# A fourth accumulation bank for the first aggregation layer, with per-layer bank and flush tables and a shared PSUM bank in the middle projection

A Trainium2 kernel in raw Bass, reviewed for correctness before it was run.

## The reference

~~~python
import numpy as np
import jax
import jax.numpy as jnp
def _softmax(x, axis=-1):
    return jax.nn.softmax(x, axis=axis)
def _gelu(x):
    return jax.nn.gelu(x, approximate=True)
def _silu(x):
    return jax.nn.silu(x)
def _sigmoid(x):
    return jax.nn.sigmoid(x)
def _layernorm(x, axis=-1, eps=1e-05):
    m = jnp.mean(x, axis=axis, keepdims=True)
    v = jnp.var(x, axis=axis, keepdims=True)
    return (x - m) / jnp.sqrt(v + eps)
def _scatter_add(tgt, idx, src, axis=0):
    return tgt.at[idx].add(src)
def _segment_sum(src, seg, n):
    return jax.ops.segment_sum(src, seg, n)
kernel_name = 'mk_gnn_ffn_d1_gnn_r8_c108a9'
def setup_inputs(seed: int=0):
    np.random.seed(seed)
    _w = jnp.asarray
    def _rec_inputs():
        import jax
        import jax.numpy as jnp
        _gk = jax.random.key(seed)
        x = -0.0003713 + 1 * jax.random.normal(jax.random.fold_in(_gk, 1), (6250, 256), jnp.float32)
        _s = jax.random.randint(jax.random.fold_in(_gk, 2), (100000,), 0, 6250, jnp.int32)
        _d = jax.random.randint(jax.random.fold_in(_gk, 3), (100000,), 0, 6250, jnp.int32)
        _loop = jnp.arange(6250, dtype=jnp.int32)
        src = jnp.concatenate([_s, _d, _loop])
        dst = jnp.concatenate([_d, _s, _loop])
        _o = jnp.argsort(dst, stable=True)
        src = src[_o]
        dst = dst[_o]
        return (x, src, dst)
    x, src, dst = _rec_inputs()
    def _L0_gnn_setup():
        import jax, jax.numpy as jnp
        import numpy as np
        ALPHA = 0.2
        LN_EPS = 1e-05
        def _gat_layer(x, src, dst, W, b, a, g, beta, N, concat):
            h = x @ W.T + b
            d = W.shape[0]
            s_src = h @ a[:d]
            s_dst = h @ a[d:]
            score = s_src[src] + s_dst[dst]
            e = jnp.exp(-jax.nn.leaky_relu(score, ALPHA))
            h_prime = jax.ops.segment_sum(e[:, None] * h[dst], src, num_segments=N)
            mu = jnp.mean(h_prime, axis=-1, keepdims=True)
            var = jnp.var(h_prime, axis=-1, keepdims=True)
            h_prime = (h_prime - mu) * jax.lax.rsqrt(var + LN_EPS) * g + beta
            return jax.nn.elu(h_prime) if concat else h_prime
        key = jax.random.key(seed)
        ks = jax.random.split(key, 13)
        N, E, F, D, H = (6250, 100000, 256, 64, 8)
        S = 0.02
        inp = {'embeds': jax.random.normal(ks[0], (N, F), dtype=jnp.float32), 'W_heads': jax.random.normal(ks[1], (H, D, F), dtype=jnp.float32) * S, 'b_heads': jax.random.normal(ks[2], (H, D), dtype=jnp.float32) * S, 'a_heads': jax.random.normal(ks[3], (H, 2 * D), dtype=jnp.float32) * S, 'g_heads': jnp.ones((H, D), dtype=jnp.float32), 'beta_heads': jnp.zeros((H, D), dtype=jnp.float32), 'W_out': jax.random.normal(ks[4], (F, D * H), dtype=jnp.float32) * S, 'b_out': jax.random.normal(ks[5], (F,), dtype=jnp.float32) * S, 'a_out': jax.random.normal(ks[6], (2 * F,), dtype=jnp.float32) * S, 'g_out': jnp.ones((F,), dtype=jnp.float32), 'beta_out': jnp.zeros((F,), dtype=jnp.float32), 'edge_index': jax.random.randint(ks[7], (2, E), 0, N, dtype=jnp.int32)}
        return inp
    _L0_gnn_all = _L0_gnn_setup()
    _L0_gnn_in = {k: v for k, v in _L0_gnn_all.items() if k in ('W_heads', 'b_heads', 'a_heads', 'g_heads', 'beta_heads', 'W_out', 'b_out', 'a_out', 'g_out', 'beta_out')}
    del _L0_gnn_all
    def _L0_ffn_setup():
        import jax, jax.numpy as jnp
        import numpy as np
        NUM_EXPERTS = 8
        TOP_K = 2
        B, S, D = (8, 1024, 256)
        def _moe(tokens, router_w, w1, b1, w2, b2):
            N = tokens.shape[0]
            E = router_w.shape[0]
            logits = tokens.astype(jnp.float32) @ router_w.astype(jnp.float32).T
            probs = jax.nn.softmax(logits, axis=-1)
            rw, re = jax.lax.top_k(probs, TOP_K)
            if TOP_K > 1:
                rw = rw / jnp.maximum(rw.sum(-1, keepdims=True), 1e-12)
            rw = rw.astype(tokens.dtype)
            combine = jnp.zeros((N, E), tokens.dtype).at[jnp.arange(N)[:, None], re].set(rw)
            out = tokens
            for e in range(E):
                h = jax.nn.gelu(tokens @ w1[e] + b1[e], approximate=False)
                y = h @ w2[e] + b2[e]
                out = out + combine[:, e:e + 1] * y
            return out
        key = jax.random.key(seed)
        ks = jax.random.split(key, 4)
        scale = 1.0 / np.sqrt(D).astype(np.float32)
        return {'input_embeddings': jax.random.normal(ks[0], (B, S, D), jnp.float32), 'router_w': jax.random.normal(ks[1], (NUM_EXPERTS, D), jnp.float32) * scale, 'w1': jax.random.normal(ks[2], (NUM_EXPERTS, D, D), jnp.float32) * scale, 'b1': jnp.zeros((NUM_EXPERTS, D), jnp.float32), 'w2': jax.random.normal(ks[3], (NUM_EXPERTS, D, D), jnp.float32) * scale, 'b2': jnp.zeros((NUM_EXPERTS, D), jnp.float32)}
    _L0_ffn_all = _L0_ffn_setup()
    _L0_ffn_in = {k: v for k, v in _L0_ffn_all.items() if k in ('router_w', 'w1', 'b1', 'w2', 'b2')}
    del _L0_ffn_all
    return {'x': x, 'src': src, 'dst': dst, 'L0_gnn_W_heads': _L0_gnn_in['W_heads'], 'L0_gnn_b_heads': _L0_gnn_in['b_heads'], 'L0_gnn_a_heads': _L0_gnn_in['a_heads'], 'L0_gnn_g_heads': _L0_gnn_in['g_heads'], 'L0_gnn_beta_heads': _L0_gnn_in['beta_heads'], 'L0_gnn_W_out': _L0_gnn_in['W_out'], 'L0_gnn_b_out': _L0_gnn_in['b_out'], 'L0_gnn_a_out': _L0_gnn_in['a_out'], 'L0_gnn_g_out': _L0_gnn_in['g_out'], 'L0_gnn_beta_out': _L0_gnn_in['beta_out'], 'L0_ffn_router_w': _L0_ffn_in['router_w'], 'L0_ffn_w1': _L0_ffn_in['w1'], 'L0_ffn_b1': _L0_ffn_in['b1'], 'L0_ffn_w2': _L0_ffn_in['w2'], 'L0_ffn_b2': _L0_ffn_in['b2']}
def reference(x, src, dst, L0_gnn_W_heads, L0_gnn_b_heads, L0_gnn_a_heads, L0_gnn_g_heads, L0_gnn_beta_heads, L0_gnn_W_out, L0_gnn_b_out, L0_gnn_a_out, L0_gnn_g_out, L0_gnn_beta_out, L0_ffn_router_w, L0_ffn_w1, L0_ffn_b1, L0_ffn_w2, L0_ffn_b2):
    import jax
    import jax.numpy as jnp
    def _L0_gnn_ref(embeds, W_heads, b_heads, a_heads, g_heads, beta_heads, W_out, b_out, a_out, g_out, beta_out, edge_index):
        import jax, jax.numpy as jnp
        import numpy as np
        ALPHA = 0.2
        LN_EPS = 1e-05
        def _gat_layer(x, src, dst, W, b, a, g, beta, N, concat):
            h = x @ W.T + b
            d = W.shape[0]
            s_src = h @ a[:d]
            s_dst = h @ a[d:]
            score = s_src[src] + s_dst[dst]
            e = jnp.exp(-jax.nn.leaky_relu(score, ALPHA))
            h_prime = jax.ops.segment_sum(e[:, None] * h[dst], src, num_segments=N)
            mu = jnp.mean(h_prime, axis=-1, keepdims=True)
            var = jnp.var(h_prime, axis=-1, keepdims=True)
            h_prime = (h_prime - mu) * jax.lax.rsqrt(var + LN_EPS) * g + beta
            return jax.nn.elu(h_prime) if concat else h_prime
        N = embeds.shape[0]
        src, dst = (edge_index[0], edge_index[1])
        H = W_heads.shape[0]
        heads = [_gat_layer(embeds, src, dst, W_heads[i], b_heads[i], a_heads[i], g_heads[i], beta_heads[i], N, concat=True) for i in range(H)]
        x = jnp.concatenate(heads, axis=1)
        out = _gat_layer(x, src, dst, W_out, b_out, a_out, g_out, beta_out, N, concat=False)
        return jax.nn.elu(out)
    def _L0_ffn_ref(input_embeddings, router_w, w1, b1, w2, b2):
        import jax, jax.numpy as jnp
        import numpy as np
        NUM_EXPERTS = 8
        TOP_K = 2
        B, S, D = (8, 1024, 256)
        def _moe(tokens, router_w, w1, b1, w2, b2):
            N = tokens.shape[0]
            E = router_w.shape[0]
            logits = tokens.astype(jnp.float32) @ router_w.astype(jnp.float32).T
            probs = jax.nn.softmax(logits, axis=-1)
            rw, re = jax.lax.top_k(probs, TOP_K)
            if TOP_K > 1:
                rw = rw / jnp.maximum(rw.sum(-1, keepdims=True), 1e-12)
            rw = rw.astype(tokens.dtype)
            combine = jnp.zeros((N, E), tokens.dtype).at[jnp.arange(N)[:, None], re].set(rw)
            out = tokens
            for e in range(E):
                h = jax.nn.gelu(tokens @ w1[e] + b1[e], approximate=False)
                y = h @ w2[e] + b2[e]
                out = out + combine[:, e:e + 1] * y
            return out
        b, s, d = input_embeddings.shape
        tokens = input_embeddings.reshape(b * s, d)
        return _moe(tokens, router_w, w1, b1, w2, b2).reshape(b, s, d)
    edge_index = jnp.stack([src, dst])
    x = x + _L0_gnn_ref(_layernorm(x, axis=-1), L0_gnn_W_heads, L0_gnn_b_heads, L0_gnn_a_heads, L0_gnn_g_heads, L0_gnn_beta_heads, L0_gnn_W_out, L0_gnn_b_out, L0_gnn_a_out, L0_gnn_g_out, L0_gnn_beta_out, edge_index)
    x = x + _L0_ffn_ref(_layernorm(x, axis=-1)[None], L0_ffn_router_w, L0_ffn_w1, L0_ffn_b1, L0_ffn_w2, L0_ffn_b2)[0]
    return x
_drawn_inputs = setup_inputs
def setup_inputs(seed=0):
    import zlib
    import numpy as np
    out = dict(_drawn_inputs(seed))
    spreads = {'L0_gnn_g_heads': (1.0, 0.2),
     'L0_gnn_beta_heads': (0.0, 0.1),
     'L0_gnn_g_out': (1.0, 0.2),
     'L0_gnn_beta_out': (0.0, 0.1),
     'L0_ffn_b1': (0.0, 0.381),
     'L0_ffn_b2': (0.0, 0.1)}
    factors = {}
    for name, (base, spread) in spreads.items():
        noise = np.random.default_rng([zlib.crc32(name.encode()), seed]).standard_normal(out[name].shape)
        drawn = base * np.exp(spread * noise) if base else spread * noise
        out[name] = jnp.asarray(drawn.astype(out[name].dtype))
    for name, factor in factors.items():
        out[name] = (out[name] * factor).astype(out[name].dtype)
    return out
~~~

## The kernel before

This version passed the check below.

Parts that the change does not touch are left out, as marked.

~~~python
import concourse.bass as bass
from concourse import mybir
from contextlib import ExitStack
FP32 = mybir.dt.float32
BF16 = mybir.dt.bfloat16
FP16 = mybir.dt.float16
I32 = mybir.dt.int32
U16 = mybir.dt.uint16
U32 = mybir.dt.uint32
ALU = mybir.AluOpType
ACT = mybir.ActivationFunctionType
AX = mybir.AxisListType
P = 128
NODES = 6250
FEAT = 256
HEADS = 8
HDIM = 64
HD = HEADS * HDIM
EDGES = 206250
EXPERTS = 8
LN_EPS = 1e-5
SLOPE = 0.2
NB = max(n for n in range(1, P + 1) if NODES % n == 0)
BLOCKS = NODES // NB
CHUNK_BLOCKS = 10
CHUNKS = BLOCKS // CHUNK_BLOCKS
assert CHUNKS * CHUNK_BLOCKS == BLOCKS and CHUNK_BLOCKS % 2 == 0 and BLOCKS % 2 == 0 and BLOCKS <= 64
EP = max(p for p in range(1, P + 1) if EDGES % p == 0)
ECOLS = EDGES // EP
PARTS = 6
PCOLS = ECOLS // PARTS
assert PARTS * PCOLS == ECOLS
PART_TILES = (EP * PCOLS + 2 * (P - 1) * BLOCKS) // P
GROUP = 4
RUN = 2
PER = GROUP // RUN
assert PER * RUN == GROUP
MOST_RUNS = (EDGES + RUN * P * BLOCKS) // (RUN * P)
MOST_TILES = MOST_RUNS * RUN
LANE_GROUPS = 2
STEPS = -(-MOST_TILES // (GROUP * LANE_GROUPS)) * GROUP * LANE_GROUPS
COLS = -(-STEPS // P) * P
RUNS = STEPS // RUN
GROUPS = STEPS // GROUP
LANE_RING = 2
LANE_CHUNKS = GROUPS // LANE_GROUPS
assert LANE_CHUNKS * LANE_GROUPS == GROUPS
PIECES = 3
SCORE_AHEAD = 3
ENTRIES = GROUPS + SCORE_AHEAD
DST_LOW = 1024
MAGIC = 1.5 * 2.0 ** 23
RUN_SHIFT = (RUN * P).bit_length() - 1
assert 1 << RUN_SHIFT == RUN * P
SUM_BANKS = 3
NOWHERES = SUM_BANKS - 1
NOWHERE = 100000.0
NO_NODE = 1000.0
EXP_SET = "natural_log_exp_and_others"
ROW1 = HD + HEADS
ROW2 = FEAT + 4
class Chain:
    def __init__(self, eng, sem, base=0):
        self.eng, self.sem, self.base, self.n = eng, sem, base, 0
    def mark(self, ins):
        ins.then_inc(self.sem, 1)
        self.n += 1
    def wait(self):
        self.eng.wait_ge(self.sem, self.base + self.n)
def hold(eng, sem, value, scratch):
    eng.wait_ge(sem, value)
# ... lines 72 to 76 left out
class Stage:
    def __init__(self, nc, ctx, sems, name):
        self.nc, self.ctx, self.sems, self.name = nc, ctx, sems, name
    def sb(self, name, shape, dt=FP32):
        return self.ctx.enter_context(self.nc.sbuf_tensor(f"{self.name}_{name}", shape, dt))
    def ps(self, name, shape, dt=FP32):
        return self.ctx.enter_context(self.nc.psum_tensor(f"{self.name}_{name}", shape, dt))
    def sem(self, name):
        return self.sems.enter_context(self.nc.semaphore(f"{self.name}_{name}"))
    def block(self):
        return self.ctx.enter_context(self.nc.Block())
def constants(nc, ctx, sems):
# ... lines 89 to 110 left out
def project_heads(nc, sems, k, x, w_heads, b_heads, a_heads, table1, s_src1):
    with ExitStack() as ctx:
# ... lines 113 to 140 left out
        VEC = 3
# ... lines 142 to 147 left out
        def _(sp):
# ... lines 149 to 164 left out
            def chunk(c):
                last = isinstance(c, int)
                for b in range(CHUNK_BLOCKS):
                    sp.wait_ge(rows_made, c * CHUNK_BLOCKS + b + 1)
                    first = c * (CHUNK_BLOCKS * NB) + b * NB
                    at = slice(first, first + NB) if last else bass.ds(first, NB)
                    sp.dma_start(table1[at, :], rows[0:NB, b % 2, :]).then_inc(stored[b % 2], 16)
            both(sp, chunk)
            for half in range(2):
# ... lines 174 to 221 left out
        def _(act):
            act.wait_ge(w_turned, 1)
            for f in range(FEAT // P):
                nc.scalar.activation(w_t[:, f, :], ps_h[:, f, :], ACT.Copy).then_inc(w_kept, 1)
            act.wait_ge(wa_made, 1)
            for f in range(FEAT // P):
                nc.scalar.activation(wa[:, f, :], ps_s[:, f, 0:2 * HEADS], ACT.Copy)
            nc.scalar.activation(ba_row[:, :], ps_t[:, 0, 0:2 * HEADS], ACT.Copy).then_inc(wa_kept, 1)
            def chunk(c):
                act.wait_ge(is_centred, c + 1)
# ... lines 232 to 243 left out
        def _(pe):
# ... lines 245 to 258 left out
            ins.then_inc(wa_made, 1)
            pe.wait_ge(w_kept, FEAT // P)
            pe.wait_ge(wa_kept, 1)
            def chunk(c):
                pe.wait_ge(is_normed, c + 1)
                def turn(b):
                    for f in range(FEAT // P):
                        ins = nc.tensor.transpose(ps_t[:, b % 2, f * NB:(f + 1) * NB], normed[0:NB, b, f * P:(f + 1) * P],
# ... lines 267 to 284 left out
def sort_edges(nc, sems, k, src, dst, node_of, local_of, step_info, first_row, lane_rows):
    with ExitStack() as ctx:
        st = Stage(nc, ctx, sems, "sort")
        RANKS = 4
# ... lines 289 to 335 left out
        SLOTS = 5
        COLUMNS = 25
        assert PCOLS % COLUMNS == 0 and COLUMNS % SLOTS == 0
        SCALED = (1, 3, 4)
        PER_TURN, SCALED_PART = COLUMNS // SLOTS * len(SCALED), PCOLS // SLOTS * len(SCALED)
# ... lines 341 to 345 left out
        TB = -(-PART_TILES // P)
# ... lines 347 to 349 left out
        QUARTER = COLS // 4
        def later(row, rows, dt):
            at = member_all[:, row * 2 * COLS:(row + rows) * 2 * COLS]
            return at.bitcast(dt).rearrange("p (r s) -> p r s", r=rows)
# ... lines 354 to 377 left out
        def _(pool):
# ... lines 379 to 382 left out
            nc.gpsimd.memset(far[:, :], 0.0).then_inc(s["zeroed"], 1)
            nc.gpsimd.memset(run_each[:, :], float(RUN)).then_inc(s["zeroed"], 1)
            nc.gpsimd.memset(start[:, :], 0.0)
            nc.gpsimd.memset(done[:, :], 0.0)
# ... lines 387 to 409 left out
        def _(dve):
# ... lines 411 to 435 left out
            for part in range(PARTS):
# ... lines 437 to 475 left out
                for b in range(BLOCKS):
                    turn = b + part * BLOCKS
                    dve.wait_ge(s["ranked"], turn + 1)
                    dve.wait_ge(s["rank_used"], turn + RANKS)
                    nc.vector.copy_predicated(place[:, part, :], member[:, b * PCOLS:(b + 1) * PCOLS].bitcast(U16),
                                              ps_r[b % RANKS][0:EP, 0:PCOLS]).then_inc(s["rank_used"], 1)
# ... lines 482 to 514 left out
            for part in range(PARTS):
# ... lines 516 to 541 left out
                if part:
                    dve.wait_ge(s["packed_turned"], part * TB)
                nc.vector.scalar_tensor_tensor(packed[:, :], high_sb[:, :], float(DST_LOW), ps_a[:, part % 2, 0:PART_TILES],
                                               ALU.mult, ALU.add).then_inc(s["packed_made"], 1)
                nc.vector.tensor_scalar(reached[:, :], count_tiles[:, 0:PART_TILES], first_tile[:, part:part + 1], None,
                                        ALU.is_ge).then_inc(s["reach_made"], 1)
                dve.wait_ge(s["step_known"], part + 1)
                for t in range(TB):
                    n = part * TB + t
                    w = min(P, PART_TILES - t * P)
                    seq.mark(nc.vector.tensor_scalar(step_of[0:w, n:n + 1], ps_d[0:w, part % 2, t:t + 1], k["iota_p"][0:w, :],
                                                     float(t * P), ALU.add, ALU.add))
                seq.wait()
            dve.wait_ge(s["step_made"], 1)
# ... lines 556 to 566 left out
            seq.mark(nc.vector.tensor_scalar(part2_i[:, :], final_i[:, :], DST_LOW - 1, None, ALU.bitwise_and))
            seq.wait()
            seq.mark(nc.vector.tensor_scalar(count_tiles[:, :], part_i[:, :], -1.0, 0.0, ALU.add, ALU.max))
            seq.wait()
            seq.mark(nc.vector.scalar_tensor_tensor(node_of[:, :], count_tiles[:, :], float(DST_LOW), part2_i[:, :],
                                                    ALU.mult, ALU.add))
            seq.wait()
            seq.mark(nc.vector.tensor_scalar(part2_i[:, :], final_i[:, :], 10, P - 1, ALU.logical_shift_right, ALU.bitwise_and))
            seq.mark(nc.vector.tensor_scalar(count_tiles[:, :], part_i[:, :], 0.0, NO_NODE, ALU.is_equal, ALU.mult))
            seq.wait()
            nc.vector.tensor_tensor(local_of[:, :], count_tiles[:, :], part2_i[:, :], ALU.add).then_inc(s["local_made"], 1)
            dve.wait_ge(s["block_known"], 4)
            dve.wait_ge(s["local_made"], 1)
            blocks = block_row[:, 1:RUNS + 1]
            last, here, turn = flags[:, 0, 0:RUNS], flags[:, 1, 0:RUNS], bank_row[:, :]
            for_flush = step_info[32:33, 0:2 * RUNS].rearrange("p (g k r) -> p g k r", k=2, r=PER)
            def for_pe(row, k, first):
                every = step_info[row:row + 1, :].rearrange("p (e k r) -> p e k r", k=3, r=PER)
                return every[:, first:first + GROUPS, k, :]
            def by_group(row):
                return row.rearrange("p (g r) -> p g r", r=PER)
            def bank_of(block, *infos):
                seq.mark(nc.vector.tensor_scalar(turn, block, -(SUM_BANKS - 1) / 2.0, 1.0 / SUM_BANKS, ALU.add, ALU.mult))
                seq.wait()
                seq.mark(nc.vector.tensor_scalar(turn, turn, MAGIC, None, ALU.add))
                seq.wait()
                seq.mark(nc.vector.tensor_scalar(turn, turn, -MAGIC, -float(SUM_BANKS), ALU.add, ALU.mult))
                seq.wait()
                seq.mark(nc.vector.tensor_tensor(turn, turn, block, ALU.add))
                seq.wait()
                for info in infos:
                    seq.mark(nc.vector.tensor_scalar(info, by_group(turn), 512.0, None, ALU.mult))
            seq.mark(nc.vector.tensor_tensor(last, blocks, block_row[:, 2:RUNS + 2], ALU.not_equal))
            seq.mark(nc.vector.tensor_copy(for_pe(96, 2, 0), by_group(blocks)))
            bank_of(blocks, for_pe(0, 0, SCORE_AHEAD), for_pe(96, 0, SCORE_AHEAD))
            seq.mark(nc.vector.tensor_scalar(here, blocks, 1.0, None, ALU.add))
            seq.wait()
            bank_of(here, for_pe(0, 1, SCORE_AHEAD), for_pe(96, 1, SCORE_AHEAD))
            seq.wait()
            seq.mark(nc.vector.scalar_tensor_tensor(here, blocks, -1.0, last, ALU.add, ALU.add))
            seq.wait()
            bank_of(here, for_flush[:, :, 0, :])
            dve.wait_ge(s["shaped"], 2)
            seq.mark(nc.vector.tensor_tensor(here, blocks, nowhere, ALU.subtract))
            seq.wait()
            seq.mark(nc.vector.tensor_tensor(here, here, last, ALU.mult))
            seq.wait()
            seq.mark(nc.vector.tensor_tensor(for_flush[:, :, 1, :], by_group(here), by_group(nowhere), ALU.add))
        @block.scalar
        def _(act):
            nc.scalar.activation(block_row[:, :], k["iota"][0:1, 0:1].to_broadcast([1, RUNS + 2]), ACT.Copy, bias=-1.0)\
                .then_inc(s["row_cleared"], 1)
            for part in range(PARTS):
                act.wait_ge(s["numbered"], part + 1)
                nc.scalar.activation(total[:, :], ps_d[:, 0, 0:PCOLS], ACT.Copy).then_inc(s["totals_out"], 1)
            act.wait_ge(s["step_made"], 1)
            act.wait_ge(s["row_cleared"], 1)
            ids = step_info[0:1, :].rearrange("p (e k r) -> p e k r", k=3, r=PER)
            EACH = QUARTER // GROUP
            for q in range(4):
                last_steps = (ps_c, ps_d)[q // 2][:, q % 2, 0:QUARTER].rearrange("p (g r j) -> p g r j", r=PER, j=RUN)[:, :, :, RUN - 1]
                n = min(EACH, GROUPS - q * EACH)
                nc.scalar.activation(ids[:, q * EACH:q * EACH + n, 2, :], last_steps[32:33, 0:n, :], ACT.Copy)
                at = slice(1 + q * EACH * PER, 1 + (q * EACH + n) * PER)
                nc.scalar.activation(block_row[:, at].rearrange("p (g r) -> p g r", r=PER), last_steps[0:1, 0:n, :], ACT.Copy, bias=-1.0)\
                    .then_inc(s["block_known"], 1)
            for part in range(PARTS):
                with act.Fori(0, PCOLS // COLUMNS) as i:
                    for j in range(COLUMNS):
                        if j % SLOTS in SCALED:
                            here, slot = SCALED.index(j % SLOTS), j % SLOTS
                            n = j // SLOTS * len(SCALED) + here
                            hold(act, s["lane_made"], i * PER_TURN + (part * SCALED_PART + n + 1), s["held_act"])
                            value_at = bass.ds(i * COLUMNS + (part * PCOLS + j), 1)
                            nc.scalar.activation(by_lane[:, slot, 0, :], plain_lane[:, here, :], ACT.Copy, scale=low[:, value_at])
                            nc.scalar.activation(by_lane[:, slot, 1, :], plain_lane[:, here, :], ACT.Copy,
                                                 scale=high[:, value_at]).then_inc(s["scaled"], 1)
                act.wait_ge(s["swept"], part + 1)
# ... lines 645 to 751 left out
class Beside:
# ... lines 753 to 755 left out
    def upto(self, step):
        while True:
            ready = [(d, n) for n, d in enumerate(self.due) if d is not None and (step is None or d <= step)]
            if not ready:
                return
            n = min(ready)[1]
            self.due[n] = next(self.works[n], None)
def done_by(rank):
    return STEPS if rank == BLOCKS - 1 else RUN * (MOST_RUNS * (rank + 1) // BLOCKS)
AHEAD = 2
TURN_AHEAD = 4
LATE = 4
EACH_TURN = {"zeroed": 1, "split": 4, "is_split": 1, "hot_made": GROUPS, "turn_made": GROUPS, "scored": GROUPS, "reduced": GROUPS,
             "added": GROUPS, "leaky": GROUPS, "is_weight": GROUPS, "brought": GROUPS, "ready": STEPS, "summed": RUNS, "taken": RUNS}
def aggregate(nc, sems, k, name, s, layer, table, row, width, heads, s_src, node_of, local_of, step_info, lane_rows, sums_of,
              beside, loads=()):
    with ExitStack() as ctx:
        st = Stage(nc, ctx, sems, name)
        by_row = heads > 1
        RING = 6
        HOTS = 3 if by_row else 2
        TURNS = 2
        rows = st.sb("rows", [P, RING, GROUP, row])
        hot = st.sb("hot", [P, HOTS, GROUP, P])
        hot_t = st.sb("hot_t", [P, TURNS, GROUP * P], BF16)
        lanes = st.sb("lanes", [P, LANE_RING, LANE_GROUPS * GROUP * P], BF16)
        pieces = st.sb("pieces", [P, BLOCKS, PIECES, heads], BF16)
        rest = hot[:, :, :, :].rearrange("p u j l -> p (u j l)")[:, 0:2 * BLOCKS * heads]\
            .rearrange("p (n b h) -> p n b h", b=BLOCKS, h=heads)
        score = st.sb("score", [P, 3, GROUP, heads])
        weight = st.sb("weight", [P, 3, GROUP, heads])
        zeros = st.sb("zeros", [P, P], BF16)
        banks = st.ps("banks", [P, SUM_BANKS * 512])
        ps_s = st.ps("ps_s", [P, 512])
        ps_k = st.ps("ps_k", [P, 512]) if by_row else None
        near = ps_k[:, 0:2 * GROUP * heads].rearrange("p (u j h) -> p u j h", u=2, h=heads) if by_row else None
        iota = ps_k[:, 512 - P:512] if by_row else k["iota"]
        base = {n: layer * count for n, count in EACH_TURN.items()}
        loaded = st.sem("loaded") if loads else None
        gathered = [st.sem(f"gathered{u}") for u in range(RING)]
        lanes_in = [st.sem(f"lanes_in{u}") for u in range(LANE_RING)]
        EACH = PIECES * heads
        ids_at = 0 if by_row else 96
        works = beside(ctx, s["taken"], loaded, len(loads))
        block = st.block()
        @block.sync
        def _(sp):
            extra = Beside(*(work() for work in works["sync"]))
            for n in range(LANE_CHUNKS):
# ... lines 805 to 811 left out
                if n == LANE_RING:
                    for there, here in loads:
                        sp.dma_start(there, here).then_inc(loaded, 16)
            extra.upto(None)
            if loads:
                sp.wait_ge(loaded, 16 * len(loads))
        @block.gpsimd
        def _(pool):
            for g in range(GROUPS):
                for j in range(GROUP):
                    step = g * GROUP + j
                    if g >= RING and j % RUN == 0:
                        pool.wait_ge(s["summed"], base["summed"] + (g - RING) * PER + j // RUN + 1)
                    nc.gpsimd.indirect_dma_start(
                        out=rows[:, g % RING, j, :], out_offset=None, in_=table[:, :],
                        in_offset=bass.IndirectOffsetOnAxis(ap=node_of[:, step:step + 1], axis=0)).then_inc(gathered[g % RING], 16)
        def flush_info(g, engine):
            _, found = nc.values_load_multi_w_load_instructions(
                step_info[32:33, g * 2 * PER:(g + 1) * 2 * PER], engines=(engine,), min_val=0,
                max_val=SUM_BANKS * 512, skip_runtime_bounds_check_because="the sort writes them within bounds")
            bank = [nc.s_assert_within(v, 0, (SUM_BANKS - 1) * 512, skip_runtime_bounds_check_because="a bank") for v in found[0:PER]]
            place = [nc.s_assert_within(v, 0, BLOCKS + NOWHERES - 1, skip_runtime_bounds_check_because="a block or none")
                     for v in found[PER:2 * PER]]
            return bank + place
        @block.vector
        def _(dve):
            seq = Chain(dve, s["split"], base["split"])
            extra = Beside(*(work() for work in works["vector"]))
            def make_turn(g):
                n, part = g // LANE_GROUPS, g % LANE_GROUPS
                dve.wait_ge(lanes_in[n % LANE_RING], 16 * (n // LANE_RING + 1))
                if g >= TURNS:
                    dve.wait_ge(s["scored"], base["scored"] + g - TURNS + 1)
                nc.vector.tensor_scalar(hot_t[:, g % TURNS, :],
                                        lanes[:, n % LANE_RING, part * GROUP * P:(part + 1) * GROUP * P],
                                        k["iota_p"][:, :], None, ALU.is_equal).then_inc(s["turn_made"], 1)
            def make_hot(g):
                if g >= HOTS:
                    dve.wait_ge(s["summed"], base["summed"] + (g - HOTS + 1) * PER)
                nc.vector.tensor_tensor(hot[:, g % HOTS, :, :], middle(iota[:, :], GROUP),
                                        column(local_of[:, g * GROUP:(g + 1) * GROUP], P), ALU.is_equal)\
# ... lines 853 to 897 left out
            for g in range(GROUPS):
                dve.wait_ge(s["is_weight"], base["is_weight"] + g + 1)
                if not by_row and g >= HOTS:
                    dve.wait_ge(s["summed"], base["summed"] + (g - HOTS + 1) * PER)
                if by_row:
                    nc.vector.tensor_copy(near[:, g % 2, :, :], weight[:, g % 3, :, :]).then_inc(s["brought"], 1)
# ... lines 904 to 919 left out
                weigh(g, 3)
                if by_row and g + AHEAD < GROUPS:
                    make_hot(g + AHEAD)
                extra.upto(g * GROUP + 3)
            extra.upto(None)
        @block.scalar
        def _(act):
            def make_weight(g):
                act.wait_ge(s["leaky"], base["leaky"] + g + 1)
                nc.scalar.activation(weight[:, g % 3, :, :], score[:, g % 3, :, :], ACT.Exp, scale=-1.0)\
                    .then_inc(s["is_weight"], 1)
            extra = Beside(*(work() for work in works["scalar"]))
            act.preload_act_table_set(EXP_SET)
            for g in range(AHEAD):
                make_weight(g)
            for g in range(GROUPS):
                info = flush_info(g, mybir.EngineType.Activation)
                for j in range(GROUP):
                    step, run, r = g * GROUP + j, g * PER + j // RUN, j // RUN
                    if j % RUN == RUN - 1:
                        bank, place = info[r], info[PER + r]
                        act.wait_ge(s["summed"], base["summed"] + run + 1)
                        nc.scalar.activation(sums_of[:, bass.ds(place * width, width)], banks[:, bass.ds(bank, width)], ACT.Copy)\
                            .then_inc(s["taken"], 1)
                    if j == 1 and g + AHEAD < GROUPS:
                        make_weight(g + AHEAD)
                    extra.upto(step)
            extra.upto(None)
        @block.tensor
        def _(pe):
            pe.wait_ge(s["zeroed"], base["zeroed"] + 1)
            for b in range(SUM_BANKS):
                for q in range(4):
                    nc.tensor.matmul(banks[:, b * 512 + q * P:b * 512 + (q + 1) * P], zeros[:, :], zeros[:, :], start=True, stop=True)
            pe.wait_ge(s["is_split"], base["is_split"] + 1)
            def source_scores(g, block):
                pe.wait_ge(s["turn_made"], base["turn_made"] + g + 1)
                if g >= 1:
                    pe.wait_ge(s["reduced"], base["reduced"] + g)
                flat = pieces[:, :, :, :].rearrange("p b c h -> p (b c h)")
                for j in range(GROUP):
                    ins = nc.tensor.matmul(ps_s[:, j * EACH:(j + 1) * EACH], hot_t[:, g % TURNS, j * P:(j + 1) * P],
                                           flat[:, bass.ds(block[j // RUN] * EACH, EACH)], start=True, stop=True)
                ins.then_inc(s["scored"], 1)
            def values(first, count):
                _, found = nc.values_load_multi_w_load_instructions(
                    step_info[ids_at:ids_at + 1, first:first + count], engines=(mybir.EngineType.PE,), min_val=0,
                    max_val=(SUM_BANKS - 1) * 512, skip_runtime_bounds_check_because="the sort writes them within bounds")
                return found
            def block_ids(found):
                return [nc.s_assert_within(v, 0, BLOCKS - 1, skip_runtime_bounds_check_because="a block") for v in found]
            extra = Beside(*(work() for work in works["tensor"]))
            for g in range(SCORE_AHEAD):
                source_scores(g, block_ids(values(g * 3 * PER + 2 * PER, PER)))
            for g in range(GROUPS):
                ahead = g + SCORE_AHEAD < GROUPS
                info = values((g + SCORE_AHEAD) * 3 * PER, (3 if ahead else 2) * PER)
                if by_row:
                    pe.wait_ge(s["hot_made"], base["hot_made"] + g + 1)
                for j in range(GROUP):
                    step, run, r = g * GROUP + j, g * PER + j // RUN, j // RUN
                    if j % RUN == 0:
                        if run >= SUM_BANKS - 1:
                            pe.wait_ge(s["taken"], base["taken"] + run - SUM_BANKS + 2)
                        nc.tensor.matmul(banks[:, bass.ds(info[PER + r], 2)], zeros[:, :], zeros[:, 0:2],
                                         start=True, stop=True, skip_group_check=True)
                    pe.wait_ge(s["ready"], base["ready"] + step + 1)
                    ins = nc.tensor.matmul(banks[:, bass.ds(info[r], width)], hot[:, g % HOTS, j, :], rows[:, g % RING, j, 0:width],
                                           start=False, stop=True, skip_group_check=True)
                    if j % RUN == RUN - 1:
                        ins.then_inc(s["summed"], 1)
                    if j == 1 and ahead:
                        source_scores(g + SCORE_AHEAD, block_ids(info[2 * PER:]))
                    extra.upto(step)
            extra.upto(None)
def project_out(nc, ctx, sems, k, taken, sums1, g_heads, beta_heads, w_out, b_out, a_out, first_row, table2, s_src2):
    st = Stage(nc, ctx, sems, "mid")
    OUT = FEAT + 2
    RQ, KQ = FEAT // P, HD // P
    FRONT = KQ * NB
    work = st.sb("work", [P, RQ, HD])
    normed, powers = work[0:NB, 0, :], work[:, 1, 0:FRONT].rearrange("p (q n) -> p q n", n=NB)
    w_t = st.sb("w_t", [P, KQ, OUT])
    a_cols = st.sb("a_cols", [P, RQ, 2])
    b_col = st.sb("b_col", [P, RQ])
    g_col, beta_col = st.sb("g_col", [P, KQ]), st.sb("beta_col", [P, KQ])
    b_row = st.sb("b_row", [P, OUT])
    rows = st.sb("rows", [P, ROW2])
    b_wide, ones = rows[:, 0:RQ * P].rearrange("p (r o) -> p r o", o=P), rows[:, 0:P]
    stats = st.sb("stats", [NB, HEADS, 6])
    mean, apart, within = (st.sb(n, [NB, HEADS]) for n in ("mean", "apart", "within"))
    root, newton, scale, bias = (st.sb(n, [NB, HEADS]) for n in ("root", "newton", "scale", "bias"))
    ps_t, ps_h, ps_u = st.ps("ps_t", [P, 512]), st.ps("ps_h", [P, 512]), st.ps("ps_u", [P, 512])
    by_q = ps_t[:, 0:FRONT].rearrange("p (q n) -> p q n", n=NB)
    names = ("w_loaded b_loaded g_loaded widened ones_made w_turned w_kept wa_made wa_kept row_made row_known vec act_seq "
             "var_ready is_root scaled is_normed turned is_power is_elu products rows_made stored")
    s = {n: st.sem(n) for n in names.split()}
    def sync():
        sp = nc.sync
        yield 0
        sp.dma_start(work[:, :, :], w_out.rearrange("(q p) f -> p q f", p=P)).then_inc(s["w_loaded"], 16)
        for side in range(2):
            part = a_out[(1 - side) * FEAT:(2 - side) * FEAT]
            sp.dma_start(a_cols[:, :, side], part.rearrange("(q p) -> p q", p=P), allow_slow_non_contiguous=True)\
                .then_inc(s["w_loaded"], 16)
        yield 4
        sp.dma_start(b_col[:, :], b_out.rearrange("(q p) -> p q", p=P), allow_slow_non_contiguous=True).then_inc(s["b_loaded"], 16)
        sp.dma_start(b_row[:, 0:FEAT], b_out.partition_broadcast(P)).then_inc(s["b_loaded"], 16)
# ... lines 1028 to 1030 left out
        for rank in range(BLOCKS):
            yield done_by(rank) + LATE + 25
            sp.wait_ge(s["rows_made"], rank + 1)
            _, (first,) = nc.values_load_multi_w_load_instructions(
                first_row[:, rank:rank + 1], engines=(mybir.EngineType.SP,), min_val=0, max_val=NODES - NB,
                skip_runtime_bounds_check_because="the sort writes them within bounds")
            sp.dma_start(table2[bass.ds(first, NB), :], rows[0:NB, :]).then_inc(s["stored"], 16)
        yield STEPS + LATE + 40
        sp.wait_ge(s["stored"], 16 * BLOCKS)
    def vector():
# ... lines 1041 to 1054 left out
        seq.mark(dve.memset(rows[:, FEAT + 1:ROW2], 0.0))
        dve.tensor_tensor(b_row[:, FEAT:OUT], b_row[:, FEAT:OUT], ps_h[:, FEAT:OUT], ALU.subtract).then_inc(s["row_known"], 1)
        dve.wait_ge(s["row_known"], 1)
        seq.wait()
        for rank in range(BLOCKS):
            done = done_by(rank) + LATE
            yield done + 3
            dve.wait_ge(taken, done_by(rank) // RUN)
            for h in range(HEADS):
                seq.mark(dve.bn_stats(stats[:, h, :], sums1[0:NB, rank * HD + h * HDIM:rank * HD + (h + 1) * HDIM]))
# ... lines 1065 to 1099 left out
    def scalar():
        act, seq = nc.scalar, Chain(nc.scalar, s["act_seq"])
        yield 14
        act.wait_ge(s["w_turned"], 1)
        act.activation(w_t[:, 0:2, 0:FEAT], ps_t[:, :].rearrange("p (q o) -> p q o", o=FEAT), ACT.Copy).then_inc(s["w_kept"], 1)
        yield 15
        act.activation(w_t[:, 2:4, 0:FEAT], ps_h[:, :].rearrange("p (q o) -> p q o", o=FEAT), ACT.Copy).then_inc(s["w_kept"], 1)
        yield 20
        act.wait_ge(s["wa_made"], 1)
        act.activation(w_t[:, :, FEAT:OUT], ps_u[:, 0:2 * KQ].rearrange("p (q o) -> p q o", o=2), ACT.Copy).then_inc(s["wa_kept"], 1)
        act.wait_ge(s["g_loaded"], 32)
        for rank in range(BLOCKS):
# ... lines 1112 to 1133 left out
                act.activation(powers[:, q, :], by_q[:, q, :], ACT.Exp, bias=beta_col[:, q:q + 1], scale=g_col[:, q:q + 1])
                ins = act.activation(by_q[:, q, :], by_q[:, q, :], ACT.Relu, bias=beta_col[:, q:q + 1], scale=g_col[:, q:q + 1])
            ins.then_inc(s["is_power"], 1)
    def tensor():
        pe = nc.tensor
        yield 10
        pe.wait_ge(s["w_loaded"], 48)
        for q in range(KQ):
            if q == 2:
                yield 11
            for r in range(RQ):
                at = q % 2 * FEAT + r * P
                ins = pe.transpose((ps_t, ps_h)[q // 2][:, at:at + P], work[:, r, q * P:(q + 1) * P], k["ident"][:, :])
        ins.then_inc(s["w_turned"], 1)
        yield 16
        for q in range(KQ):
            for r in range(RQ):
                pe.matmul(ps_u[:, 2 * q:2 * q + 2], work[:, r, q * P:(q + 1) * P], a_cols[:, r, :], start=r == 0, stop=r == RQ - 1)
        yield 17
        pe.wait_ge(s["widened"], 2)
        for r in range(RQ):
            ins = pe.matmul(ps_u[:, 2 * KQ:2 * KQ + 2], b_wide[:, r, :], a_cols[:, r, :], start=r == 0, stop=r == RQ - 1)
        ins.then_inc(s["wa_made"], 1)
        yield 23
        pe.wait_ge(s["w_kept"], 2)
        pe.wait_ge(s["wa_kept"], 1)
        pe.wait_ge(s["ones_made"], 1)
        for q in range(KQ):
            ins = pe.matmul(ps_h[:, 0:OUT], ones, w_t[:, q, :], start=q == 0, stop=q == KQ - 1)
        ins.then_inc(s["row_made"], 1)
        for rank in range(BLOCKS):
            done = done_by(rank) + LATE
            yield done + 11
            pe.wait_ge(s["is_normed"], 2 * (rank + 1))
            if rank:
                pe.wait_ge(s["is_elu"], rank)
            for q in range(KQ):
                ins = pe.transpose(by_q[:, q, :], normed[:, q * P:(q + 1) * P], k["ident"][0:NB, 0:NB])
            ins.then_inc(s["turned"], 1)
            for q in range(KQ):
                yield done + 19 + q
                pe.wait_ge(s["is_elu"], rank + 1)
                if rank:
                    pe.wait_ge(s["rows_made"], rank)
                else:
                    pe.wait_ge(s["row_known"], 1)
                ins = pe.matmul(ps_h[0:NB, 0:OUT], powers[:, q, :], w_t[:, q, :], start=q == 0, stop=q == KQ - 1)
            ins.then_inc(s["products"], 1)
    return {"sync": [sync], "vector": [vector], "scalar": [scalar], "tensor": [tensor]}
def experts(nc, ctx, sems, k, taken, loaded, weights_loaded, sums2, x, g_out, beta_out, router_w, w1_sb, b1, w2_sb, b2, first_row, out):
    st = Stage(nc, ctx, sems, "moe")
    KQ = FEAT // P
    PAIRS, PAIR = BLOCKS // 2, 2 * NB
    LAST_EXPERT = PAIRS * EXPERTS - 1
# ... lines 1188 to 1206 left out
    combine_t = st.sb("combine_t", [EXPERTS, PAIR])
    ps_h = st.ps("ps_h", [P, 2, 512])
    ps_y, ps_x = st.ps("ps_y", [P, 512]), st.ps("ps_x", [P, 512])
    hidden_ps = ps_h[:, :, 0:KQ * PAIR].rearrange("p b (u n) -> p b u n", n=PAIR)
    sums_ps = ps_y[0:NB, 0:2 * FEAT].rearrange("p (h f) -> p h f", f=FEAT)
# ... lines 1212 to 1258 left out
    def front_vector():
# ... lines 1260 to 1269 left out
        for rank in range(BLOCKS):
            done, pair, half = done_by(rank) + LATE, rank // 2, rank % 2
            given_h, first_h = given[:, half, :], first[:, half, :]
            yield done + 3
            dve.wait_ge(taken, RUNS + done_by(rank) // RUN)
            seq.mark(dve.bn_stats(stats[:, :], sums2[0:NB, rank * FEAT:(rank + 1) * FEAT]))
            seq.wait()
# ... lines 1277 to 1349 left out
            seq.wait()
            dve.tensor_tensor(here, here, column(share[:, :], EXPERTS), ALU.mult).then_inc(s["combined"], 1)
    def body_vector():
        dve = nc.vector
        for pair in range(PAIRS):
            here = result[:, pair % 2, :, :]
            for e in range(-1, EXPERTS):
# ... lines 1357 to 1359 left out
                if e < 0:
                    dve.wait_ge(s["is_base"], 2 * (pair + 1))
                    dve.tensor_tensor(here, sums_ps, here, ALU.add).then_inc(s["sums_used"], 1)
                else:
                    dve.wait_ge(s["combined"], pair + 1)
# ... lines 1365 to 1491 left out
def build(nc, t):
    with ExitStack() as ctx, ExitStack() as sems:
# ... lines 1494 to 1501 left out
        table1 = nc.dram_tensor("table1", [NODES, ROW1], FP32, kind="Internal").ap()
        table2 = nc.dram_tensor("table2", [NODES, ROW2], FP32, kind="Internal").ap()
        lane_rows = nc.dram_tensor("lane_rows", [COLS, P], BF16, kind="Internal").ap()
# ... lines 1505 to 1509 left out
        with ExitStack() as heads:
            sums1 = heads.enter_context(nc.sbuf_tensor("sums1", [P, (BLOCKS + NOWHERES) * HD], FP32))
            def project(inner, taken, loaded, count):
                return project_out(nc, inner, sems, k, taken, sums1, gnn["g_heads"], gnn["beta_heads"], gnn["W_out"], gnn["b_out"],
                                   gnn["a_out"], first_row, table2, s_src2)
# ... lines 1515 to 1520 left out
        loads = [(sb[:, q, :, :], w[:, q * P:(q + 1) * P, :].rearrange("e p f -> p e f"))
                 for sb, w in ((w1_sb, ffn["w1"]), (w2_sb, ffn["w2"])) for q in range(FEAT // P)]
        def mix(inner, taken, loaded, count):
            return experts(nc, inner, sems, k, taken, loaded, count, sums2, t["x"], gnn["g_out"], gnn["beta_out"], ffn["router_w"],
                           w1_sb, ffn["b1"], w2_sb, ffn["b2"], first_row, t["out"])
        aggregate(nc, sems, k, "out", agg, 1, table2, ROW2, FEAT, 1, s_src2[:, :].unsqueeze(2), node_of, local_of, step_info, lane_rows,
                  sums2, mix, loads)
def kernel(**inputs):
# ... lines 1529 to 1533 left out
    for name, value in inputs.items():
        arrays[f"in_{name}"] = a = np.ascontiguousarray(value)
        tensors[name] = nc.dram_tensor(f"in_{name}", a.shape, mybir.dt.from_np(a.dtype), kind="ExternalInput").ap()
    tensors["out"] = nc.dram_tensor("out", (NODES, FEAT), FP32, kind="ExternalOutput").ap()
# ... lines 1538 to 1540 left out
~~~

## The change

The first graph-attention layer gets four PSUM accumulation banks instead of three, so that TensorE can run one more run ahead of ScalarE's flushes. The second layer keeps three. The sort now writes bank offsets separately for each layer, with flush tables in rows 32 and 64 of `step_info`. To pay for the extra bank, `project_out` lets the small products `ps_u` share `ps_t`'s bank, with added waits around its reuse. The number of dump slots stays at two, and ScalarE waits on its own earlier flush before it writes one again.

~~~diff
--- before.py
+++ after.py
@@ -51,10 +51,11 @@
 DST_LOW = 1024
 MAGIC = 1.5 * 2.0 ** 23
 RUN_SHIFT = (RUN * P).bit_length() - 1
 assert 1 << RUN_SHIFT == RUN * P
-SUM_BANKS = 3
-NOWHERES = SUM_BANKS - 1
+BANKS_OF = (4, 3)
+NOWHERES = 2
+FLUSH_AT = (32, 64)
 NOWHERE = 100000.0
 NO_NODE = 1000.0
 EXP_SET = "natural_log_exp_and_others"
 ROW1 = HD + HEADS
@@ -578,24 +579,25 @@
             dve.wait_ge(s["block_known"], 4)
             dve.wait_ge(s["local_made"], 1)
             blocks = block_row[:, 1:RUNS + 1]
             last, here, turn = flags[:, 0, 0:RUNS], flags[:, 1, 0:RUNS], bank_row[:, :]
-            for_flush = step_info[32:33, 0:2 * RUNS].rearrange("p (g k r) -> p g k r", k=2, r=PER)
+            flush_rows = [step_info[at:at + 1, 0:2 * RUNS].rearrange("p (g k r) -> p g k r", k=2, r=PER) for at in FLUSH_AT]
             def for_pe(row, k, first):
                 every = step_info[row:row + 1, :].rearrange("p (e k r) -> p e k r", k=3, r=PER)
                 return every[:, first:first + GROUPS, k, :]
             def by_group(row):
                 return row.rearrange("p (g r) -> p g r", r=PER)
             def bank_of(block, *infos):
-                seq.mark(nc.vector.tensor_scalar(turn, block, -(SUM_BANKS - 1) / 2.0, 1.0 / SUM_BANKS, ALU.add, ALU.mult))
-                seq.wait()
-                seq.mark(nc.vector.tensor_scalar(turn, turn, MAGIC, None, ALU.add))
-                seq.wait()
-                seq.mark(nc.vector.tensor_scalar(turn, turn, -MAGIC, -float(SUM_BANKS), ALU.add, ALU.mult))
-                seq.wait()
-                seq.mark(nc.vector.tensor_tensor(turn, turn, block, ALU.add))
-                seq.wait()
-                for info in infos:
+                for banks, info in zip(BANKS_OF, infos):
+                    seq.wait()
+                    seq.mark(nc.vector.tensor_scalar(turn, block, -(banks - 1) / 2.0, 1.0 / banks, ALU.add, ALU.mult))
+                    seq.wait()
+                    seq.mark(nc.vector.tensor_scalar(turn, turn, MAGIC, None, ALU.add))
+                    seq.wait()
+                    seq.mark(nc.vector.tensor_scalar(turn, turn, -MAGIC, -float(banks), ALU.add, ALU.mult))
+                    seq.wait()
+                    seq.mark(nc.vector.tensor_tensor(turn, turn, block, ALU.add))
+                    seq.wait()
                     seq.mark(nc.vector.tensor_scalar(info, by_group(turn), 512.0, None, ALU.mult))
             seq.mark(nc.vector.tensor_tensor(last, blocks, block_row[:, 2:RUNS + 2], ALU.not_equal))
             seq.mark(nc.vector.tensor_copy(for_pe(96, 2, 0), by_group(blocks)))
             bank_of(blocks, for_pe(0, 0, SCORE_AHEAD), for_pe(96, 0, SCORE_AHEAD))
@@ -604,15 +606,16 @@
             bank_of(here, for_pe(0, 1, SCORE_AHEAD), for_pe(96, 1, SCORE_AHEAD))
             seq.wait()
             seq.mark(nc.vector.scalar_tensor_tensor(here, blocks, -1.0, last, ALU.add, ALU.add))
             seq.wait()
-            bank_of(here, for_flush[:, :, 0, :])
+            bank_of(here, *(row[:, :, 0, :] for row in flush_rows))
             dve.wait_ge(s["shaped"], 2)
             seq.mark(nc.vector.tensor_tensor(here, blocks, nowhere, ALU.subtract))
             seq.wait()
             seq.mark(nc.vector.tensor_tensor(here, here, last, ALU.mult))
             seq.wait()
-            seq.mark(nc.vector.tensor_tensor(for_flush[:, :, 1, :], by_group(here), by_group(nowhere), ALU.add))
+            for row in flush_rows:
+                seq.mark(nc.vector.tensor_tensor(row[:, :, 1, :], by_group(here), by_group(nowhere), ALU.add))
         @block.scalar
         def _(act):
             nc.scalar.activation(block_row[:, :], k["iota"][0:1, 0:1].to_broadcast([1, RUNS + 2]), ACT.Copy, bias=-1.0)\
                 .then_inc(s["row_cleared"], 1)
@@ -774,8 +777,9 @@
         by_row = heads > 1
         RING = 6
         HOTS = 3 if by_row else 2
         TURNS = 2
+        SUM_BANKS = BANKS_OF[layer]
         rows = st.sb("rows", [P, RING, GROUP, row])
         hot = st.sb("hot", [P, HOTS, GROUP, P])
         hot_t = st.sb("hot_t", [P, TURNS, GROUP * P], BF16)
         lanes = st.sb("lanes", [P, LANE_RING, LANE_GROUPS * GROUP * P], BF16)
@@ -826,9 +830,9 @@
                         out=rows[:, g % RING, j, :], out_offset=None, in_=table[:, :],
                         in_offset=bass.IndirectOffsetOnAxis(ap=node_of[:, step:step + 1], axis=0)).then_inc(gathered[g % RING], 16)
         def flush_info(g, engine):
             _, found = nc.values_load_multi_w_load_instructions(
-                step_info[32:33, g * 2 * PER:(g + 1) * 2 * PER], engines=(engine,), min_val=0,
+                step_info[FLUSH_AT[layer]:FLUSH_AT[layer] + 1, g * 2 * PER:(g + 1) * 2 * PER], engines=(engine,), min_val=0,
                 max_val=SUM_BANKS * 512, skip_runtime_bounds_check_because="the sort writes them within bounds")
             bank = [nc.s_assert_within(v, 0, (SUM_BANKS - 1) * 512, skip_runtime_bounds_check_because="a bank") for v in found[0:PER]]
             place = [nc.s_assert_within(v, 0, BLOCKS + NOWHERES - 1, skip_runtime_bounds_check_because="a block or none")
                      for v in found[PER:2 * PER]]
@@ -938,8 +942,10 @@
                     step, run, r = g * GROUP + j, g * PER + j // RUN, j // RUN
                     if j % RUN == RUN - 1:
                         bank, place = info[r], info[PER + r]
                         act.wait_ge(s["summed"], base["summed"] + run + 1)
+                        if SUM_BANKS - 1 > NOWHERES and run >= NOWHERES:
+                            act.wait_ge(s["taken"], base["taken"] + run - NOWHERES + 1)
                         nc.scalar.activation(sums_of[:, bass.ds(place * width, width)], banks[:, bass.ds(bank, width)], ACT.Copy)\
                             .then_inc(s["taken"], 1)
                     if j == 1 and g + AHEAD < GROUPS:
                         make_weight(g + AHEAD)
@@ -1008,9 +1014,10 @@
     b_wide, ones = rows[:, 0:RQ * P].rearrange("p (r o) -> p r o", o=P), rows[:, 0:P]
     stats = st.sb("stats", [NB, HEADS, 6])
     mean, apart, within = (st.sb(n, [NB, HEADS]) for n in ("mean", "apart", "within"))
     root, newton, scale, bias = (st.sb(n, [NB, HEADS]) for n in ("root", "newton", "scale", "bias"))
-    ps_t, ps_h, ps_u = st.ps("ps_t", [P, 512]), st.ps("ps_h", [P, 512]), st.ps("ps_u", [P, 512])
+    ps_t, ps_h = st.ps("ps_t", [P, 512]), st.ps("ps_h", [P, 512])
+    ps_u = ps_t
     by_q = ps_t[:, 0:FRONT].rearrange("p (q n) -> p q n", n=NB)
     names = ("w_loaded b_loaded g_loaded widened ones_made w_turned w_kept wa_made wa_kept row_made row_known vec act_seq "
              "var_ready is_root scaled is_normed turned is_power is_elu products rows_made stored")
     s = {n: st.sem(n) for n in names.split()}
@@ -1145,8 +1152,9 @@
                 at = q % 2 * FEAT + r * P
                 ins = pe.transpose((ps_t, ps_h)[q // 2][:, at:at + P], work[:, r, q * P:(q + 1) * P], k["ident"][:, :])
         ins.then_inc(s["w_turned"], 1)
         yield 16
+        pe.wait_ge(s["w_kept"], 1)
         for q in range(KQ):
             for r in range(RQ):
                 pe.matmul(ps_u[:, 2 * q:2 * q + 2], work[:, r, q * P:(q + 1) * P], a_cols[:, r, :], start=r == 0, stop=r == RQ - 1)
         yield 17
@@ -1166,8 +1174,10 @@
             yield done + 11
             pe.wait_ge(s["is_normed"], 2 * (rank + 1))
             if rank:
                 pe.wait_ge(s["is_elu"], rank)
+            else:
+                pe.wait_ge(s["row_known"], 1)
             for q in range(KQ):
                 ins = pe.transpose(by_q[:, q, :], normed[:, q * P:(q + 1) * P], k["ident"][0:NB, 0:NB])
             ins.then_inc(s["turned"], 1)
             for q in range(KQ):
~~~

## The check

The check is the build for the chip, then a run in the instruction-level simulator with its race detector on. The run must end, and the outputs must be finite and agree with the reference within bounds. The ways it can end:

A. it passes
B. a data race: two accesses to the same memory (SBUF, PSUM or DRAM) that nothing orders, a PSUM bank conflict among them
C. a semaphore race: a wait that different increments can meet, or an increment or clear that is not ordered with a wait and can change what the wait sees
D. deadlock or hang: instructions wait on each other for ever, whether the build finds the cycle, the simulator stops, or the run times out
E. NaN or inf turns up in an output or on the way
F. wrong values: finite, but they differ from the reference by more than the check allows
G. a read of memory that was never written or still holds another tile's data, or an access out of bounds
H. the build refuses the kernel: no space, an operand or instruction that the hardware rules do not allow, or a check of the builder such as low-precision accumulation
I. the chip stops the program with an error

## The review, before the run

**PSUM space.** Layer 0 holds `banks` 4, `ps_s` 1, `ps_k` 1, `ps_t` 1 and `ps_h` 1, which is 8. Layer 1 holds 3 + 1, and `experts` adds 2 + 1 + 1, which is 8. Both fit exactly.

**Bank arithmetic.** For 4 banks, `(b - 1.5) * 0.25` gives -0.375, -0.125, 0.125, 0.375 and then 0.625. Rounding with `MAGIC` yields floor(b/4) without ties. Block -1 gives -0.625, which rounds to -1 and so to bank 3. Every offset lies in 0..1536, inside the bounds of `values` and `flush_info`. `zip(BANKS_OF, infos)` pairs rows 0 and 32 with 4, and rows 96 and 64 with 3. These match `ids_at` and `FLUSH_AT[layer]`. Each pass starts with `seq.wait()`, so rewriting `turn` is ordered after its last reader.

**Bank reuse, layer 0.** PE at `run` waits for `taken >= run - 2`, so the flushes of run-2 and run-1 may be in flight. Let c be the block of run-2. PE writes block(run) and clears block(run)+1. A flush reads its own block if it is the block's last run, otherwise the block before. The cases (last of run-2, last of run-1) are:
- (0,0): write c, clear c+1; both flushes read c-1.
- (0,1): write c+1, clear c+2; reads c-1 and c.
- (1,0): write c+1, clear c+2; both flushes read c.
- (1,1): write c+2, clear c+3; reads c and c+1.

All are distinct modulo 4. Self-loops give every block a run, so block numbers step by at most one. Layer 1 keeps its old condition, `taken >= run - 1` with three banks.

**First use of bank 3.** The zeroing loop runs over `range(SUM_BANKS)`, so an early flush of bank 3 reads zeros. The written-bits left in the last 128 columns only cause adding onto zero.

**Dump slots.** Two slots were safe before because PE's wait implied that flush run-2 had finished. With four banks that no longer holds. `act.wait_ge(s["taken"], base["taken"] + run - NOWHERES + 1)` restores the same bound. It waits on an instruction already issued on the same engine, so it cannot hang.

**`ps_u = ps_t`.**
- PE's first small product overwrites columns that ScalarE copies into `w_t[:, 0:2, ...]`. `pe.wait_ge(s["w_kept"], 1)` covers that copy, which is the first of two in-order increments.
- The groups in this bank run one after another. A later `start` clears written-bits but not finished sums, as the Trainium skill's page on PSUM states.
- ScalarE's read of columns 0..7 ends with `wa_kept`, which PE awaits before the `ones` product.
- The remaining reader should be VectorE, taking columns 8..9 into `b_row`. That value feeds the subtraction that increments `row_known`. The new `else` branch makes rank 0's transposes wait for it.
- Later ranks already wait for `is_elu`.

**Deadlock.** PE's step-16 wait needs ScalarE step 14, which needs `w_turned` from PE step 11 and flushes of runs already summed. Rank 0's `row_known` wait adds nothing circular: `is_normed` for rank 0 needs `scaled`, which comes after `row_known` in VectorE's program order, and PE already waits for `is_normed` there.

**Downstream counts.** `project_out` and `experts` wait on cumulative `taken`. ScalarE still increments it once per run, so `base` and `done_by` are unaffected.

**Names and shapes.** `SUM_BANKS` is now local to `aggregate`, and every visible use is inside it. Row 64 starts on a 32-partition boundary, and a flush row needs 1712 of the 2586 columns.

**Least trusted place.** The `ps_t`/`ps_u` sharing, because VectorE's read of `ps_u` is in omitted lines. Next come two assumptions: that row 64 of `step_info` is free, and that no hidden line of the sort still names the global `SUM_BANKS`. Nothing visible contradicts these.

A 0.86, B 0.05, C 0.01, D 0.02, E 0.005, F 0.02, G 0.01, H 0.02, I 0.005

Forecast: A

## The result

The version passed the check. It also gave the right result on a Trainium2 chip.

## An earlier try

An earlier version of this change failed with a data race:

~~~text
RaceCondition: Single-core race (core 0)
WRITE(sums1) without proper synchronization with prior op WRITE(sums1) which is Activation instruction #2091, but this WRITE is only synchronized with Activation instructions through #2090.
Prior Instruction I-26549 : ACT Activation out=[dt.float32@sums1_set:R[Activation_tmp_26547][[26624, 128], [1, 512]]] in=[dt.float32@heads_banks_set:R[Activation_tmp_26541][[2048, 128], [1, 512]], 0, 1, 0] func=ActivationFunctionType.Copy  update:S[shared_agg_taken]++1
Current Instruction I-26584 : ACT Activation out=[dt.float32@sums1_set:R[Activation_tmp_26582][[26624, 128], [1, 512]]] in=[dt.float32@heads_banks_set:R[Activation_tmp_26576][[2048, 128], [1, 512]], 0, 1, 0] func=ActivationFunctionType.Copy  update:S[shared_agg_taken]++1
~~~

From that version to this one:

~~~diff
--- before.py
+++ after.py
@@ -937,18 +937,20 @@
             for g in range(AHEAD):
                 make_weight(g)
             for g in range(GROUPS):
                 info = flush_info(g, mybir.EngineType.Activation)
                 for j in range(GROUP):
                     step, run, r = g * GROUP + j, g * PER + j // RUN, j // RUN
                     if j % RUN == RUN - 1:
                         bank, place = info[r], info[PER + r]
                         act.wait_ge(s["summed"], base["summed"] + run + 1)
+                        if SUM_BANKS - 1 > NOWHERES and run >= NOWHERES:
+                            act.wait_ge(s["taken"], base["taken"] + run - NOWHERES + 1)
                         nc.scalar.activation(sums_of[:, bass.ds(place * width, width)], banks[:, bass.ds(bank, width)], ACT.Copy)\
                             .then_inc(s["taken"], 1)
                     if j == 1 and g + AHEAD < GROUPS:
                         make_weight(g + AHEAD)
                     extra.upto(step)
             extra.upto(None)
         @block.tensor
         def _(pe):
             pe.wait_ge(s["zeroed"], base["zeroed"] + 1)
~~~

## Which parts matter

Each of these was run through the same check:

- the change without its part at lines 942 to 1012 (from `nc.scalar.activation(sums_of[:, bass.ds(place * width, width)], banks[`) of the kernel before: was refused by the build ("AssertionError: ran out of PSUM while allocating tensor mid_ps_u (dt.float32[128, 512]) /   line 803, in aggregate: works = beside(ctx, s["taken"], loaded, len(loads)) /   line 1520, in project: return project_out(nc, inner, sems, k, taken, sums1, gnn["g_heads"], gnn["beta_heads"], gnn["W_out"], gnn["b_out"],")
- the change without its part at lines 1149 to 1170 (from `for q in range(KQ):`) of the kernel before: failed with a data race ("PsumBankConflict: PSUM bank conflict (core 0): PE WRITE(mid_ps_t) and the earlier Activation READ(mid_ps_t) both use PSUM bank 6, partitions 0-31, and nothing orders them: the earlier instruction is Activation instruction #2102 and engine PE is only synchronized with Activation instructions through #2099. Two engines may not access one 2048-byte PSUM bank within the same 32-partition quadrant at the same time, reads included and whether or not their bytes overlap (here partitions 0-127 on Activation and 0-127 on PE): the bank is one single-ported RAM per")

## Why

**Dump slots in `sums1`.** This is the place that an earlier try decides. ScalarE flushes every run. A run that does not end its block goes to one of two spare slots (`NOWHERES = 2`), so a flush may write the same slot as the flush two runs before it.

With three banks, PE held the run's clearing matmul until `taken` reached `run - SUM_BANKS + 2`, which is run-1. Flushes 0 to run-2 had then finished, and the flush's wait on `summed` carried that ordering to ScalarE.

With four banks PE waits only for run-2, so flush run-2 may still be in flight when flush `run` starts. The earlier try lacked the added wait and failed there: WRITE(sums1) followed an Activation WRITE of `sums1`, with the engine synchronised to one instruction too few.

The cure is `act.wait_ge(s["taken"], base["taken"] + run - NOWHERES + 1)`. At run 2 it needs 1, which is flush 0; in general it needs flush run-2. That flush precedes the wait in ScalarE's own order, so it cannot hang. In layer 1, `SUM_BANKS - 1 > NOWHERES` is 2 > 2, so nothing is added and PE's old wait still carries the bound. The lines that set the alternation of the slots are left out, so the period of two is inferred from `NOWHERES` and the message.

**Accumulation banks.** When PE starts a run in layer 0, flushes run-2 and run-1 may both be reading. Let run-2 lie in block c.
- If run-1 is in c and ends it, the flushes read c-1 and c, while PE writes c+1 and clears c+2. Modulo 3, c+2 equals c-1, so the looser wait with three banks could collide (not run). Modulo 4 the four differ.
- If both runs end their blocks, the set is c, c+1, c+2, c+3, again distinct modulo 4.

Layer 1 keeps three banks and the tighter wait. Its offsets come from rows 96 and 64, through `zip(BANKS_OF, infos)`, `ids_at` and `FLUSH_AT[layer]`. A layer that took the other's flush row would flush some blocks from banks PE did not fill for them (not run).

**PSUM space.** Layer 0 with four banks needs 4 + `ps_s` + `ps_k` + `ps_t` + `ps_h`, which is all eight. The run without the part at lines 942 to 1012 was refused with "ran out of PSUM while allocating tensor mid_ps_u". That part holds both the dump-slot wait and `ps_u = ps_t`. The refusal speaks only for the second; the earlier try speaks for the first.

**The shared bank.** ScalarE copies the turned weights out of `ps_t` into `w_t[:, 0:2, 0:FEAT]`, and PE then writes `ps_u` into the same bank. The order comes from `pe.wait_ge(s["w_kept"], 1)`, the increment on that copy.

The run without the part at lines 1149 to 1170 failed with a PsumBankConflict between a PE WRITE(mid_ps_t) and an Activation READ(mid_ps_t). ScalarE's other early read of this bank, into `w_t[:, :, FEAT:OUT]`, ends with `wa_kept`. PE waits on that before its next write there, so the conflict points to the `w_kept` wait.

**Not settled.** The same part also held the `else` branch that waits on `row_known` before rank 0's transposes. No run removes it alone. PE also waits on `is_normed`, and VectorE waits on `row_known` before its rank loop, so the branch may be redundant. VectorE's read of `ps_u` is in lines left out.

## On a chip

The version also gave the right result on a Trainium2 chip, so the pass is confirmed there. A right result does not by itself show that every narrow window is closed, since the Trainium skill's page on PSUM says the hardware neither stalls nor arbitrates a bank collision; that rests on the waits in the code and the clean race detector.

## The review in hindsight

The forecast of A was right, and it was reached by counting. The deciding step was "Two slots were safe before because PE's wait implied that flush run-2 had finished. With four banks that no longer holds." That is the race the earlier try hit, and the review matched it to the added ScalarE wait and checked that the wait cannot hang.

The second useful step was naming `pe.wait_ge(s["w_kept"], 1)` as what keeps PE's small products off the columns ScalarE still reads. The run without that part conflicted on the same pair of engines and the same bank. The PSUM total of eight was also right, as the build's refusal without the sharing confirms.

The review named the `ps_t`/`ps_u` sharing as least trusted because VectorE's read was not visible. That was a fair place for doubt, and no run isolates the `row_known` wait even now. No real flaw stands out.

## What to carry to other kernels

When a producer is allowed to run one step further ahead, look for every other buffer that its old wait protected by accident. Here a looser PE wait on PSUM banks removed the semaphore ordering between two ScalarE writes to SBUF. Off TensorE, writes by one engine to the same bytes still need an ordering that the race detector can see. When two PSUM tensors are merged into one bank, list each access to either tensor, reads included, and find the wait that stands between it and the next access from another engine.
